# A change to a kernel

A Trainium2 kernel in raw Bass. Each change is traced through the code before it is run; then its result is given, and at the end why.

## The inputs

The reference program's inputs, by name, type and shape:

~~~text
x: float32 [8, 1024, 512]
ctx_1024: float32 [8, 1024, 512]
L0_xattn_Wq: float32 [512, 512]
L0_xattn_bq: float32 [512]
L0_xattn_Wk: float32 [512, 512]
L0_xattn_bk: float32 [512]
L0_xattn_Wv: float32 [512, 512]
L0_xattn_bv: float32 [512]
L0_xattn_Wo: float32 [512, 512]
L0_xattn_bo: float32 [512]
L0_ffn_expert_sel: float32 [16, 512]
L0_ffn_keys: float32 [16, 512, 128]
L0_ffn_values: float32 [16, 128, 512]
L0_ffn_route_scale: float32 [1]
~~~

## The kernel

This version passes the check below. Parts that the changes do not touch are left out, as marked.

~~~python
from contextlib import ExitStack
import concourse.bass as bass
from concourse import mybir
ALU = mybir.AluOpType
ACT = mybir.ActivationFunctionType
F32 = mybir.dt.float32
F32R = mybir.dt.float32r
BF16 = mybir.dt.bfloat16
AX_X = mybir.AxisListType.X
P = 128
B, SEQ, D = 8, 1024, 512
HEADS, DK = 16, 32
C = D // P
NT = SEQ // P
HG = P // DK
TILES = C * NT
GROUP = NT * HG
UNITS = C * GROUP
HALF = SEQ // 2
NE, TOPK = 16, 4
BLK = 512
NB = B * SEQ // BLK
TB = BLK // P
EPS = 1e-5
SCALE = 1.0 / float(DK) ** 0.5
MASKED = -1e30
BIG = 3e38
CREDIT = 64
# ... lines 29 to 39 stand in the diff
class Steps:
    def __init__(self, items):
        self.items = items
        self.total = {}
        self.ordinal = {}
        self.seen = {}
        for it in items:
            self.seen[it] = dict(self.total)
            self.total[it[0]] = self.total.get(it[0], 0) + 1
            self.ordinal[it] = self.total[it[0]]
class Count:
    def __init__(self, steps, before):
        self.steps, self.before = steps, before
# ... lines 53 to 59 left out
def project_steps(par, prepare_next, load_next):
# ... lines 61 to 67 left out
    items, waiting = [("load", par)] if load_next else [], []
    for n, job in enumerate(jobs):
        for it in at.pop(n, []) + [("job", *job)]:
            items.append(it)
            if it[0] == "job":
                for earlier in waiting:
                    items += leave(earlier)
# ... lines 75 to 78 left out
    items = [("load", 0), ("load", 1)]
    for t in range(TB):
        items += [("ln_stats", 0, t), ("ln_rstd", 0, t), ("ln_apply", 0, t)]
        for what in ("tc", "tx"):
            items += [("job", what, 0, t)] + leave((what, 0, t))
    return Steps(items + [("settle",)])
def attention_steps(mine, after, ahead):
    at = {}
    def put(slot, *steps):
        at.setdefault(slot, []).extend(steps)
    def exists(n):
        return mine if n >= 0 else after
    if mine:
        if not after:
# ... lines 93 to 99 stand in the diff
        put(5, ("res_bias", 0))
        put(9, ("res_bias", 1))
        for t in range(NT):
            s0 = 6 + 2 * OUT_PIECES * t
            for piece in range(OUT_PIECES):
                put(s0 + 2 * piece, ("out", t, piece))
            put(s0 + 2 * OUT_PIECES, ("out_evac", t), ("store", t))
# ... lines 107 to 112 stand in the diff
            if mine:
                items += [("score", s)]
            if s % 2 and exists(s - 3):
# ... lines 116 to 131 stand in the diff
def prepare(par, t):
    return [("ln3_stats", par, t), ("ln3_rstd", par, t), ("ln3_apply", par, t)]
ROUTE = ("logits", "logits_evac", "logits_turn", "sigmoid", "choose", "weigh", "gates_turn", "gates_evac")
def block_steps(par, last):
    at = {}
    if not last:
        for t in range(TB):
            at.setdefault(t, []).extend(prepare(1 - par, t))
            at.setdefault(t + 1, []).append(("turn2", 1 - par, t))
            at.setdefault(t + 2, []).append(("turn2_evac", 1 - par, t))
        for n, kind in enumerate(ROUTE):
            at.setdefault(TB + 2 + n, []).append((kind, 1 - par))
    items = [] if last else [("load_x2", 1 - par)]
    for e in range(NE):
        if e + 1 < NE:
            items += [("gate", par, e + 1), ("hidden", par, e + 1)]
        elif not last:
# ... lines 149 to 152 left out
def first_block_steps():
    items = [("load_x2", 0)]
    for t in range(TB):
        items += prepare(0, t) + [("turn2", 0, t), ("turn2_evac", 0, t)]
    return Steps(items + [(kind, 0) for kind in ROUTE] + [("gate", 0, 0), ("hidden", 0, 0)])
def build_kernel(nc, x, ctx_in, wq, bq, wk, bk, wv, bv, wo, bo, sel, keys, values, route_scale, out):
    xf = x.rearrange("b s d -> (b s) d")
    cf = ctx_in.rearrange("b s d -> (b s) d")
    outf = out.rearrange("b s d -> (b s) d")
    x2f = nc.dram_tensor("x2_scratch", (B * SEQ, D), F32, kind="Internal").ap()
    qk_scratch = {q: nc.dram_tensor(f"{q}_scratch", (2, D, B * SEQ), F32, kind="Internal").ap() for q in "qk"}
    v_scratch = nc.dram_tensor("v_scratch", (B * SEQ, D), F32, kind="Internal").ap()
    with ExitStack() as whole:
        def sem(name):
            return whole.enter_context(nc.semaphore(name))
        psum = [whole.enter_context(nc.psum_tensor(f"bank{i}", [P, 512], F32)) for i in range(8)]
        def wait_alone(eng, semaphore, value):
            eng.wait_ge(semaphore, value)
            if not isinstance(value, int) and eng.engine in waited:
                eng.sem_inc(waited[eng.engine], 1)
        def rounds_of(first, steady, final, count):
            def rounds(eng, walk):
                def before(b):
                    return lambda k: b * steady.total.get(k, 0) + first.total.get(k, 0)
                walk(first, Count(first, lambda k: 0), 0, True)
                with eng.Fori(0, count) as b:
                    walk(steady, Count(steady, before(b)), b, False)
                walk(final, Count(final, before(count)), count, False)
            return rounds
        waited = {nc.gpsimd.engine: sem("pool_waited"), nc.vector.engine: sem("dve_waited"),
                  nc.sync.engine: sem("sp_waited"), nc.tensor.engine: sem("pe_waited")}
        stats_done, rstd_done, xn_ready = sem("stats_done"), sem("rstd_done"), sem("xn_ready")
        job_full, job_hi, job_free = sem("job_full"), sem("job_hi"), sem("job_free")
        scores, masked, exped = sem("scores"), sem("masked"), sem("exped")
        inverted, normed = sem("inverted"), sem("normed")
        transposed, pt_by_act, pt_by_dve = sem("transposed"), sem("pt_by_act"), sem("pt_by_dve")
        pv_done, o_hi, o_free = sem("pv_done"), sem("o_hi"), sem("o_free")
# ... lines 190 to 209 left out
        credits = [stats_done, rstd_done, xn_ready, job_full, job_hi, job_free, *qk_stored, *v_stored,
                   scores, masked, exped, inverted, normed, transposed, pt_by_act, pt_by_dve, pv_done, o_hi,
                   o_free, out_full, out_free, res_ready, *stored, *out_stored,
# ... lines 213 to 219 left out
        ident = whole.enter_context(nc.sbuf_tensor("ident", [P, P], F32))
        ident_bf = whole.enter_context(nc.sbuf_tensor("ident_bf", [P, P], BF16))
        pick = whole.enter_context(nc.sbuf_tensor("pick", [P, NE], BF16))
        half_neg = whole.enter_context(nc.sbuf_tensor("half_neg", [P, 1], F32))
        scale_col = whole.enter_context(nc.sbuf_tensor("scale_col", [P, 1], F32))
        with ExitStack() as attention:
            wo_w = [attention.enter_context(nc.sbuf_tensor(f"wo_{n}", [P, C, D], F32R)) for n in ("hi", "lo")]
            bias_o = attention.enter_context(nc.sbuf_tensor("bias_o", [P, D], F32))
            window = attention.enter_context(nc.sbuf_tensor("window", [P, 3 * P], F32))
            with ExitStack() as phase1:
                def sb(name, shape, dt=F32):
                    return phase1.enter_context(nc.sbuf_tensor(name, shape, dt))
                w = {n: [sb(f"w{n}_{part}", [P, C, D], F32R) for part in ("hi", "lo")] for n in "qkv"}
# ... lines 233 to 235 left out
                with nc.sbuf_tensor("w_raw", [P, 4, C, D], F32) as w_raw, nc.Block() as block:
                    @block.sync
                    def _(sp):
                        for n, src in enumerate((wq, wk, wv, wo)):
                            sp.dma_start(w_raw[:, n], src.rearrange("(c p) n -> p c n", p=P)).then_inc(got_weight, 16)
                        for n, src in (("q", bq), ("k", bk)):
                            sp.dma_start(bias[n][:], src.rearrange("(c p) -> p c", p=P),
# ... lines 243 to 248 left out
                    def _(act):
                        act.wait_ge(got_weight, 64)
                        for n, name in enumerate("qkvo"):
                            act.copy(w[name][0][:], w_raw[:, n]).then_inc(weight_hi, 1)
                    @block.vector
                    def _(dve):
                        for n, name in enumerate("qkvo"):
# ... lines 256 to 259 left out
                    def _(pool):
# ... lines 261 to 265 left out
                        pool.memset(window[:], 0.0).then_inc(pool_own, 1)
# ... lines 267 to 276 left out
                        pool.affine_select(out=window[:], in_=window[:], compare_op=ALU.is_ge, fill=MASKED, base=0,
                                           pattern=[[1, 3 * P]], channel_multiplier=-1).then_inc(pool_own, 1)
                        pool.wait_ge(pool_own, 10)
                        pool.affine_select(out=window[:], in_=window[:], compare_op=ALU.is_ge, fill=MASKED,
# ... lines 281 to 287 left out
                x_t = [[sb(f"x_t{par}_{n}", [P, C, BLK], F32R) for n in ("hi", "lo")] for par in range(2)]
                c_t = [[sb(f"c_t{par}_{n}", [P, C, BLK], F32R) for n in ("hi", "lo")] for par in range(2)]
# ... lines 290 to 297 left out
                behind_turns = len(evacs) - 1 - evacs.index(("tx", 1, TB - 1))
                def job_bank(n, job):
                    return psum[(n.steps.ordinal[("job", *job)] - 1) % NBANK]
                def qk_slot(par, g, q):
                    number = (par * C + g) * 2 + "qk".index(q)
                    return number, number % NSTAGE
                with nc.Block() as block:
                    @block.sync
                    def _(sp):
                        def walk(steps, n, b, is_first):
                            base = b * (2 * BLK) if isinstance(b, int) else sp.snap(b * (2 * BLK))
                            for it in steps.items:
                                kind, args = it[0], it[1:]
                                if kind == "load":
# ... lines 312 to 316 left out
                                    for dst, src in ((x_in, xf), (c_in, cf)):
                                        sp.dma_start(dst[par][:], src[bass.ds(at, BLK), :].rearrange(
                                            "(t p) d -> p t d", p=P)).then_inc(got_in[par], 16)
                                elif kind == "store" and args[0] == "qk":
                                    _, par, g, q = args
                                    _, slot = qk_slot(par, g, q)
                                    wait_alone(sp, job_free, n.upto(("evac", *args)))
                                    sp.dma_start(qk_scratch[q][:, g * P:g * P + P, bass.ds(base + par * BLK, BLK)
                                                               ].rearrange("a p n -> p a n"),
                                                 qk_stage[:, slot].bitcast(F32)).then_inc(qk_stored[slot], 16)
# ... lines 327 to 347 left out
                    def _(act):
                        def walk(steps, n, b, is_first):
                            for it in steps.items:
                                kind, args = it[0], it[1:]
                                if kind != "round":
                                    continue
                                bank = job_bank(n, args)
                                if args[0] == "qk":
                                    _, par, g, q = args
                                    number, slot = qk_slot(par, g, q)
                                    act.wait_ge(qk_stored[slot], b * (16 * 4 * C // NSTAGE)
                                                + (CREDIT + 16 * (number // NSTAGE)))
                                    act.wait_ge(job_full, n.upto(("job", *args)))
                                    act.activation(qk_stage[:, slot, 0, :], bank[:], ACT.Identity,
                                                   bias=bias[q][:, g:g + 1]).then_inc(job_hi, 1)
                                else:
                                    what, par, t = args
                                    dst = (x_t if what == "tx" else c_t)[par][0]
                                    act.wait_ge(job_full, n.upto(("job", *args)))
                                    act.copy(dst[:, :, t * P:t * P + P],
                                             bank[:].rearrange("p (c n) -> p c n", c=C)).then_inc(job_hi, 1)
                        rounds1(act, walk)
                    @block.vector
                    def _(dve):
                        def walk(steps, n, b, is_first):
# ... lines 373 to 378 left out
                            for it in steps.items:
# ... lines 380 to 394 left out
                                elif kind == "evac" and args[0] == "qk":
                                    _, par, g, q = args
                                    _, slot = qk_slot(par, g, q)
                                    wait_alone(dve, job_hi, n.upto(("round", *args)))
                                    dve.scalar_tensor_tensor(out=qk_stage[:, slot, 1, :], in0=job_bank(n, args)[:],
                                                             scalar=bias[q][:, g:g + 1],
                                                             in1=qk_stage[:, slot, 0, :].bitcast(F32),
# ... lines 402 to 409 left out
                                elif kind == "evac":
                                    what, par, t = args
                                    hi, lo = (x_t if what == "tx" else c_t)[par]
                                    wait_alone(dve, job_hi, n.upto(("round", *args)))
                                    dve.tensor_tensor(lo[:, :, t * P:t * P + P],
                                                      job_bank(n, args)[:].rearrange("p (c n) -> p c n", c=C),
                                                      hi[:, :, t * P:t * P + P].bitcast(F32),
# ... lines 417 to 419 left out
                    def _(pe):
                        def walk(steps, n, b, is_first):
                            for it in steps.items:
# ... lines 423 to 425 left out
                                if kind != "job":
                                    continue
                                bank = job_bank(n, args)
                                pe.wait_ge(job_free, n.before("evac") + (CREDIT + n.steps.ordinal[it] - NBANK))
                                if args[0] == "tx":
                                    _, par, t = args
                                    pe.wait_ge(xn_ready, n.upto(("ln_apply", par, t)))
                                    for c in range(C):
                                        last = pe.transpose(bank[:, c * P:c * P + P],
                                                            x_norm[:, t % 2, c * P:c * P + P], ident[:])
                                elif args[0] == "tc":
# ... lines 437 to 440 left out
                                    for c in range(C):
                                        last = pe.transpose(bank[:, c * P:c * P + P],
                                                            c_in[par][:, t, c * P:c * P + P], ident[:])
                                elif args[0] == "qk":
                                    _, par, g, q = args
                                    src = (x_t if q == "q" else c_t)[par]
                                    if g == 0 and q == "q":
                                        pe.wait_ge(job_free, n.ahead("evac", it, behind_turns))
                                    for m, (c, a, s) in enumerate([(c, a, s) for c in range(C) for a, s in PRODUCTS]):
                                        last = pe.matmul(bank[:], w[q][a][:, c, g * P:g * P + P], src[s][:, c, :],
                                                         start=(m == 0), stop=(m == 3 * C - 1))
                                else:
                                    _, par, t = args
                                    for m, (c, s, a) in enumerate([(c, s, a) for c in range(C) for s, a in PRODUCTS]):
                                        last = pe.matmul(bank[:], c_t[par][s][:, c, t * P:t * P + P],
                                                         w["v"][a][:, c, :], start=(m == 0), stop=(m == 3 * C - 1))
                                last.then_inc(job_full, 1)
                        rounds1(pe, walk)
            with ExitStack() as phase2:
                def sb(name, shape, dt=F32):
                    return phase2.enter_context(nc.sbuf_tensor(name, shape, dt))
                stack = {q: [sb(f"stack_{q}{i}", [P, HG, SEQ], F32R) for i in range(2)] for q in "qk"}
                v_group = [sb(f"v_group{i}", [P, NT, P]) for i in range(2)]
                neg_scores = sb("neg_scores", [P, NSM, 3 * P])
                neg_max, row_sum, row_inv = sb("neg_max", [P, RING]), sb("row_sum", [P, RING]), sb("row_inv", [P, RING])
                probs = sb("probs", [P, RING, 3 * P])
                probs_t = sb("probs_t", [P, NQT, HG, 3 * P])
# ... lines 468 to 474 stand in the diff
                        walk(attention_steps(True, True, True), b)
                    walk(attention_steps(True, True, False), B - 1)
                    walk(attention_steps(False, True, False), B)
                def done(b, per_batch, number):
                    return b * per_batch + (CREDIT + number + 1)
                def keys_of(t):
                    return (P if t == 0 else 0), (2 * P if t == NT - 1 else 3 * P)
                def unit(u):
# ... lines 483 to 498 stand in the diff
                    return o_new[part][:, g, cols] if g < 2 else o_t[part][:, g, cols]
                with nc.Block() as block:
                    @block.sync
                    def _(sp):
                        def walk(items, b):
                            here = b * SEQ if isinstance(b, int) else sp.snap(b * SEQ)
                            for it in items:
                                kind, args = it[0], it[1:]
                                if kind == "load_qk":
                                    g = args[0]
                                    token = here + SEQ * (g // C)
                                    wait_alone(sp, scores, done(b, UNITS, (g - 1) * GROUP - 1))
                                    f0 = g % C * P
                                    for q, parts_of in (("q", (0, 0, 1)), ("k", (0, 1, 0))):
                                        for row, part in enumerate(parts_of):
                                            src = qk_scratch[q][part, f0:f0 + P, bass.ds(token, SEQ)]
                                            sp.dma_start(stack[q][g % 2][DK * row:DK * row + DK].bitcast(F32),
                                                         src.rearrange("(h p) n -> p h n", p=DK)
                                                         ).then_inc(got_qk[g % 2], 16)
# ... lines 518 to 524 stand in the diff
                                                 ).then_inc(got_v[g % 2], 16)
                                elif kind == "o_move":
                                    wait_alone(sp, o_free, done(b, 2 * C, 3))
                                    wait_alone(sp, out_full, done(b, NT, -1))
                                    for part in range(2):
                                        sp.dma_start(o_t[part][:, 0:2, :].bitcast(F32),
                                                     o_new[part][:].bitcast(F32)).then_inc(o_moved, 16)
                                elif kind == "load_res":
                                    t = args[0]
                                    wait_alone(sp, stored[t % 2], b * (8 * NT) + (CREDIT + 16 * (t // 2) - 8 * NT))
                                    sp.dma_start(res[:, t % 2, :], xf[bass.ds(here + (t * P - SEQ), P), :]
                                                 ).then_inc(got_res[t % 2], 16)
                                elif kind == "store":
                                    t = args[0]
                                    wait_alone(sp, out_free, done(b, NT, t - NT))
# ... lines 540 to 542 left out
                        for s in stored:
                            sp.wait_ge(s, CREDIT + 8 * NT * B)
                    @block.gpsimd
                    def _(pool):
                        def walk(items, b):
                            for it in items:
                                kind, args = it[0], it[1:]
                                if kind == "norm":
                                    u = args[0]
                                    g, t, h = unit(u)
                                    lo, hi = keys_of(t)
                                    p = probs[:, u % RING, lo:hi]
                                    wait_alone(pool, inverted, done(b, UNITS // 2, u // 2))
                                    pool.tensor_scalar(p, p, row_inv[:, u % RING:u % RING + 1], 1.0,
                                                       ALU.mult, ALU.mult).then_inc(normed, 1)
                                elif kind == "res_bias":
                                    t = args[0]
                                    wait_alone(pool, got_res[t % 2], b * (8 * NT) + (16 * (t // 2 + 1) - 8 * NT))
# ... lines 561 to 564 left out
                    def _(act):
                        def walk(items, b):
                            for it in items:
                                kind, args = it[0], it[1:]
                                if kind == "score":
                                    u = args[0]
                                    g, t, h = unit(u)
                                    lo, hi = keys_of(t)
                                    act.wait_ge(transposed, done(b, UNITS, u - RING))
                                    act.wait_ge(masked, done(b, UNITS, u))
                                    act.activation(probs[:, u % RING, lo:hi], neg_scores[:, u % NSM, lo:hi], ACT.Exp,
                                                   bias=neg_max[:, u % RING:u % RING + 1], scale=-1.0,
                                                   accum_out=row_sum[:, u % RING:u % RING + 1]).then_inc(exped, 1)
                                elif kind == "turn" and args[0] % 2 == 0:
                                    move_turned(act, args[0], b)
                                elif kind == "o_evac":
                                    g, half = args
                                    if g not in (0, 1):
                                        act.wait_ge(out_full, done(b, NT, (half - 1) * (NT // 2) - 1 - (
# ... lines 584 to 591 stand in the diff
                        def walk(items, b):
                            for it in items:
                                kind, args = it[0], it[1:]
                                if kind == "score":
                                    u = args[0]
                                    g, t, h = unit(u)
                                    lo, hi = keys_of(t)
# ... lines 599 to 605 stand in the diff
                                elif kind == "invert":
                                    u = 2 * args[0]
                                    wait_alone(dve, normed, done(b, UNITS, u + 1 - RING))
                                    wait_alone(dve, exped, done(b, UNITS, u + 1))
                                    dve.reciprocal(row_inv[:, u % RING:u % RING + 2],
                                                   row_sum[:, u % RING:u % RING + 2]).then_inc(inverted, 1)
                                elif kind == "turn" and args[0] % 2 == 1:
                                    move_turned(dve, args[0], b)
# ... lines 614 to 620 stand in the diff
                                    t = args[0]
                                    wait_alone(dve, res_ready, done(b, NT, t - NT))
                                    wait_alone(dve, out_full, done(b, NT, t - NT))
                                    dve.tensor_tensor(res[:, t % 2, :], out_bank[:], res[:, t % 2, :],
                                                      ALU.add).then_inc(out_free, 1)
                        rounds2(dve, walk)
                    @block.tensor
                    def _(pe):
                        def walk(items, b):
                            for it in items:
                                kind, args = it[0], it[1:]
                                if kind == "score":
                                    u = args[0]
                                    g, t, h = unit(u)
# ... lines 635 to 644 stand in the diff
                                elif kind == "turn":
# ... lines 646 to 683 stand in the diff
                                    bank = out_bank
                                    if piece == 0:
                                        pe.wait_ge(o_moved, b * 32)
                                        pe.wait_ge(o_free, done(b, 2 * C, t // (NT // 2) - 2))
                                        pe.wait_ge(out_free, done(b, NT, t - NT - 1))
                                    products = [(c, a, v) for c in range(C) for a, v in PRODUCTS]
                                    per_piece = 3 * C // OUT_PIECES
                                    for m in range(piece * per_piece, (piece + 1) * per_piece):
                                        c, a, v = products[m]
                                        last = pe.matmul(bank[:], o_t[a][:, c, t * P:t * P + P], wo_w[v][:, c, :],
                                                         start=(m == 0), stop=(m == 3 * C - 1))
                                    if piece == OUT_PIECES - 1:
                                        last.then_inc(out_full, 1)
                        def diagonal(pieces, first_col, count):
                            ap = pieces[:, :, first_col:first_col + P]
                            if count == 1:
                                return ap
                            steps_ = [list(d) for d in ap.ap]
                            steps_[1][0] -= P
                            return bass.AP(tensor=ap.tensor, offset=ap.offset, ap=steps_)
                        rounds2(pe, walk)
        with ExitStack() as phase3:
            def sb(name, shape, dt=F32):
                return phase3.enter_context(nc.sbuf_tensor(name, shape, dt))
            keys_w = [sb(f"keys_{n}", [P, NE, C, P], F32R) for n in ("hi", "lo")]
            values_w = [sb(f"values_{n}", [P, NE, D], F32R) for n in ("hi", "lo")]
            sel_w = [sb(f"sel_{n}", [P, C, P], F32R) for n in ("hi", "lo")]
            with nc.sbuf_tensor("w_stage", [P, 2, 2048], F32) as w_stage, \
                    nc.sbuf_tensor("sel_raw", [NE, D], F32) as sel_raw:
# ... lines 713 to 719 left out
                with nc.Block() as block:
                    @block.sync
                    def _(sp):
                        sp.dma_start(sel_raw[:], sel).then_inc(got_weight, 16)
                        for n, (what, e) in enumerate(loads):
                            if n >= 2:
                                sp.wait_ge(split_lo, n - 1)
                            dst = w_stage[:, n % 2, :]
                            if what == "keys":
                                src = keys[e:e + per_load].rearrange("e (c p) h -> p (e c) h", p=P)
                                dst = dst.rearrange("p (ec h) -> p ec h", h=P)
                            else:
                                src = values[e:e + per_load].rearrange("e h n -> h e n")
                                dst = dst.rearrange("p (e n) -> p e n", n=D)
                            sp.dma_start(dst, src).then_inc(got_stage[n % 2], 16)
                    @block.scalar
                    def _(act):
                        for n in range(len(loads)):
                            act.wait_ge(got_stage[n % 2], 16 * (n // 2 + 1))
                            act.copy(target(n, 0), w_stage[:, n % 2, :]).then_inc(split_hi, 1)
                    @block.vector
                    def _(dve):
# ... lines 742 to 745 left out
                        turned = psum[0][:, 0:C * NE].rearrange("p (c e) -> p c e", c=C)
# ... lines 747 to 755 left out
                    def _(pe):
                        pe.wait_ge(got_weight, 80)
                        for c in range(C):
                            last = pe.transpose(psum[0][:, c * NE:c * NE + NE], sel_raw[:, c * P:c * P + P],
                                                ident[0:NE, 0:NE])
                        last.then_inc(sel_turned, 1)
# ... lines 762 to 764 left out
            x2_t = [[sb(f"x2_t{par}_{n}", [P, C, BLK], F32R) for n in ("hi", "lo")] for par in range(2)]
            gated_f = sb("gated_f", [P, 2, BLK])
            gated_w = [sb(f"gated_{n}", [P, 2, BLK], F32R) for n in ("hi", "lo")]
# ... lines 768 to 774 left out
            row = sb("row", [P, 4, TB])
            gates = sb("gates", [P, 3, TB, NE])
            parts = sb("parts", [P, TB, 3 * NE], BF16)
            out_bank, hidden_bank, gate_bank, misc_bank = psum[0:4], psum[4:6], psum[6], psum[7]
# ... lines 779 to 783 left out
            with nc.Block() as block:
# ... lines 785 to 815 left out
                def _(act):
                    def walk(steps, n, b, is_first):
                        for it in steps.items:
                            kind, args = it[0], it[1:]
                            if kind == "gate":
# ... lines 821 to 823 left out
                                act.copy(gate_sb[:, e % 2, :], gate_bank[:]).then_inc(gate_ready, 1)
                            elif kind == "hidden":
# ... lines 826 to 828 left out
                                act.copy(gated_w[0][:, e % 2, :], gated_f[:, e % 2, :]).then_inc(gated_hi, 1)
                            elif kind == "turn2_evac":
                                par, t = args
                                act.wait_ge(turned2, n.upto(("turn2", par, t)))
                                act.copy(x2_t[par][0][:, :, t * P:t * P + P],
# ... lines 834 to 840 left out
                def _(dve):
# ... lines 842 to 846 left out
                    def walk(steps, n, b, is_first):
# ... lines 848 to 856 left out
                        for it in steps.items:
# ... lines 858 to 925 left out
                            elif kind == "final":
                                par, t = args
                                wait_alone(dve, value_done, n.upto(("value", par, NE - 1)))
                                dve.tensor_tensor(x2[par][:, t, :], out_bank[t][:], x2[par][:, t, :],
# ... lines 930 to 932 left out
                def _(pe):
                    def walk(steps, n, b, is_first):
                        for it in steps.items:
# ... lines 936 to 943 left out
                            elif kind == "hidden":
# ... lines 945 to 948 left out
                                for m, (c, a, m_x) in enumerate([(c, a, m_x) for c in range(C) for a, m_x in PRODUCTS]):
                                    last = pe.matmul(hidden_bank[e % 2][:], keys_w[a][:, e, c, :],
                                                     x2_t[par][m_x][:, c, :], start=(m == 0), stop=(m == 3 * C - 1))
                                last.then_inc(hidden_full, 1)
                            elif kind == "value":
# ... lines 954 to 956 left out
                                for t in range(TB):
                                    if e == 0:
                                        pe.wait_ge(finals, n.ahead("final", it, TB - 1 - t))
                                    for m, (a, v) in enumerate(PRODUCTS):
                                        last = pe.matmul(out_bank[t][:], gated_w[a][:, e % 2, t * P:t * P + P],
                                                         values_w[v][:, e, :], start=(e == 0 and m == 0),
                                                         stop=(e == NE - 1 and m == 2))
                                last.then_inc(value_done, 1)
                            elif kind == "turn2":
# ... lines 966 to 969 left out
                                for c in range(C):
                                    last = pe.transpose(misc_bank[:, c * P:c * P + P],
                                                        x2_norm[:, t % 2, c * P:c * P + P], ident[:])
                                last.then_inc(turned2, 1)
                            elif kind == "logits":
                                par = args[0]
                                pe.wait_ge(x2t_ready, n.ahead("turn2_evac", it))
                                for m, (c, a, m_x) in enumerate([(c, a, m_x) for c in range(C) for a, m_x in PRODUCTS]):
                                    last = pe.matmul(misc_bank[:], sel_w[a][:, c, :], x2_t[par][m_x][:, c, :],
                                                     start=(m == 0), stop=(m == 3 * C - 1))
                                last.then_inc(logits_done, 1)
                            elif kind == "logits_turn":
                                wait_alone(pe, logits_out, n.upto(("logits_evac", args[0])))
                                for t in range(TB):
                                    last = pe.transpose(misc_bank[:, t * NE:t * NE + NE],
                                                        logits_sb[:, t * P:t * P + P], ident[0:NE, 0:NE])
                                last.then_inc(logits_tok, 1)
                            elif kind == "gates_turn":
                                wait_alone(pe, gates_ready, n.upto(("weigh", args[0])))
                                turned = misc_bank[0:3 * NE, 0:BLK // 2].bitcast(BF16)
                                for t in range(TB):
                                    last = pe.transpose(turned[:, t * P:t * P + P], parts[:, t, :], ident_bf[:])
                                last.then_inc(gates_turned, 1)
# ... lines 993 to 1000 left out
    arrays, args = {}, []
# ... lines 1002 to 1009 left out
~~~

## The check

Each version is built for the chip and then run in the instruction-level simulator with its race detector on. The run must end, and the outputs must be finite and agree with the reference within bounds. A version can fail by a data race, a semaphore race, a deadlock, NaN or inf, wrong values, a read of memory that it has not written, or a refusal by the build. The simulator fills memory that was never written with NaN and refuses most reads of bytes that still belong to an earlier tile. The race detector takes semaphore waits and drains, with what follows from them, as order. Queue order serves between TensorE's matmuls and transposes, except in the row-tile case below; on another engine it does not order a compute instruction's write after an earlier compute instruction's read, whatever the distance. It also counts as data races, when nothing orders them, two engines on one PSUM bank and 32-partition quadrant, reads included; two matmuls from different row tiles of one tiling mode into one bank and quadrant; and two Pool instructions in which different Q7 cores both read or both write the same 16 partitions, the cores being counted from each operand's start partition. A wait on an engine's compute instruction covers its earlier compute instructions. Most reads of SBUF or PSUM bytes last written under another tensor's name are refused, padding included.

## Change 1, to the kernel above

~~~diff
--- before.py
+++ after.py
@@ -29,11 +29,15 @@
 LAG = 8
 RING = 16
 NSM = 4
-NSCORE = 3
+NBUF = 3
 NQT = 4
 NBANK = 8
 NSTAGE = 4
 PRODUCTS = ((0, 0), (0, 1), (1, 0))
+PV_STEPS = tuple((k, half, LAG + 1 + slot) for k, half, slot in (
+    (0, 0, 8), (1, 0, 12), (2, 0, 16), (3, 0, 20), (4, 0, 24),
+    (3, 1, 27), (4, 1, 28), (5, 1, 30), (6, 1, 32), (7, 1, 34)))
+PV_TOTAL = C * len(PV_STEPS)
 OUT_PIECES = 6
 LOAD_QK = 16 * 6
 LOAD_IN = 16 * 2
@@ -93,7 +97,7 @@
             put(-1, ("load_qk", 0), ("load_v", 0))
         for g in range(C if ahead else C - 1):
             put(g * GROUP, ("load_qk", g + 1))
-            put(g * GROUP + 12, ("load_v", g + 1))
+            put(g * GROUP + 13, ("load_v", g + 1))
         put(UNITS - 26, ("o_move",))
     if after:
         put(0, ("load_res", 0), ("load_res", 1))
@@ -107,6 +111,13 @@
             if t + 2 < NT:
                 put(s0 + 2 * OUT_PIECES, ("load_res", t + 2))
                 put(s0 + 2 * OUT_PIECES + 8, ("res_bias", t + 2))
+    for g in range(-1, C):
+        if exists(g):
+            for n, (k, half, slot) in enumerate(PV_STEPS):
+                if 0 <= g * GROUP + slot < UNITS:
+                    put(g * GROUP + slot, ("pv", g, k, half))
+                    if n + 1 == len(PV_STEPS) or PV_STEPS[n + 1][1] != half:
+                        put(g * GROUP + slot, ("o_evac", g, half))
     items = []
     for s in range(-1, UNITS):
         if s >= 0:
@@ -116,16 +127,6 @@
                 items += [("invert", (s - 3) // 2), ("norm", s - 3), ("norm", s - 2)]
             if exists(s - LAG):
                 items += [("turn", s - LAG)]
-            u = s - LAG - 2
-            if u % HG == HG - 1 and exists(u):
-                tile = u // HG
-                t = tile % NT
-                items += [("pv", k) for k in ([tile - 1] if t else []) + ([tile] if t == NT - 1 else [])]
-            u = s - LAG - 4
-            if u % HG == HG - 1 and exists(u):
-                g, t = divmod(u // HG, NT)
-                if t in (NT // 2 + 1, NT - 1):
-                    items += [("o_evac", g, 0 if t == NT // 2 + 1 else 1)]
         items += at.pop(s, [])
     assert not at
     return items
@@ -468,7 +469,7 @@
                 o_t = [sb(f"o_t_{n}", [P, C, SEQ], F32R) for n in ("hi", "lo")]
                 o_new = [sb(f"o_new_{n}", [P, 2, SEQ], F32R) for n in ("hi", "lo")]
                 res = sb("res", [P, 2, D])
-                score_bank, turn_bank, o_bank, out_bank = psum[0:NSCORE], psum[3:5], psum[5:7], psum[7]
+                score_bank, turn_bank, o_bank, out_bank = psum[0:NBUF], psum[NBUF:2 * NBUF], psum[6], psum[7]
                 def rounds2(eng, walk):
                     walk(attention_steps(True, False, True), 0)
                     with eng.Fori(1, B - 1) as b:
@@ -483,16 +484,25 @@
                     tile, h = divmod(u, HG)
                     g, t = divmod(tile, NT)
                     return g, t, h
+                def ring_slot(u):
+                    return u % UNITS % NBUF
+                def earlier_in_ring(u):
+                    return next(e for e in range(u - 1, u - 2 * NBUF, -1) if ring_slot(e) == ring_slot(u))
+                def pv_number(g, k, half):
+                    return g * len(PV_STEPS) + [step[:2] for step in PV_STEPS].index((k, half))
+                def last_reader(tile):
+                    g, t = divmod(tile, NT)
+                    return pv_number(g, min(t + 1, NT - 1, NT // 2 if t < NT // 2 else NT), t // (NT // 2))
                 def move_turned(eng, u, b):
                     g, t, h = unit(u)
                     lo, hi = keys_of(t)
-                    wait_alone(eng, pv_done, done(b, TILES, u // HG - NQT + 1))
+                    wait_alone(eng, pv_done, done(b, PV_TOTAL, last_reader(u // HG - NQT)))
                     wait_alone(eng, transposed, done(b, UNITS, u))
                     dst = probs_t[:, t % NQT, h, lo:hi]
                     if u % 2 == 0:
-                        eng.copy(dst, turn_bank[0][:, lo:hi]).then_inc(pt_by_act, 1)
+                        eng.copy(dst, turn_bank[ring_slot(u)][:, lo:hi]).then_inc(pt_by_act, 1)
                     else:
-                        eng.tensor_copy(dst, turn_bank[1][:, lo:hi]).then_inc(pt_by_dve, 1)
+                        eng.tensor_copy(dst, turn_bank[ring_slot(u)][:, lo:hi]).then_inc(pt_by_dve, 1)
                 def o_place(part, g, half):
                     g %= C
                     cols = slice(half * HALF, half * HALF + HALF)
@@ -518,7 +528,7 @@
                                 elif kind == "load_v":
                                     g = args[0]
                                     token = here + SEQ * (g // C)
-                                    wait_alone(sp, pv_done, done(b, TILES, (g - 1) * NT - 1))
+                                    wait_alone(sp, pv_done, done(b, PV_TOTAL, pv_number(g - 2, NT - 1, 1)))
                                     f0 = g % C * P
                                     sp.dma_start(v_group[g % 2][:], v_scratch[bass.ds(token, SEQ), f0:f0 + P
                                                                               ].rearrange("(t p) d -> p t d", p=P)
@@ -584,8 +594,8 @@
                                             0 if g > 0 else NT)))
                                     elif not (isinstance(b, int) and b == 0):
                                         act.wait_ge(o_moved, b * 32)
-                                    act.wait_ge(pv_done, done(b, TILES, g * NT + (NT // 2 if half == 0 else NT - 1)))
-                                    act.copy(o_place(0, g, half), o_bank[half][:]).then_inc(o_hi, 1)
+                                    act.wait_ge(pv_done, done(b, PV_TOTAL, pv_number(g, NT // 2 if half == 0 else NT - 1, half)))
+                                    act.copy(o_place(0, g, half), o_bank[:]).then_inc(o_hi, 1)
                         rounds2(act, walk)
                     @block.vector
                     def _(dve):
@@ -599,7 +609,7 @@
                                     wait_alone(dve, exped, done(b, UNITS, u - NSM))
                                     wait_alone(dve, scores, done(b, UNITS, u))
                                     dve.tensor_tensor_reduce(out=neg_scores[:, u % NSM, lo:hi],
-                                                             in0=score_bank[u % NSCORE][:, lo:hi], in1=window[:, lo:hi],
+                                                             in0=score_bank[ring_slot(u)][:, lo:hi], in1=window[:, lo:hi],
                                                              scale=-SCALE, scalar=BIG, op0=ALU.add, op1=ALU.min,
                                                              accum_out=neg_max[:, u % RING:u % RING + 1]
                                                              ).then_inc(masked, 1)
@@ -614,7 +624,7 @@
                                 elif kind == "o_evac":
                                     g, half = args
                                     wait_alone(dve, o_hi, done(b, 2 * C, 2 * g + half))
-                                    dve.tensor_tensor(o_place(1, g, half), o_bank[half][:],
+                                    dve.tensor_tensor(o_place(1, g, half), o_bank[:],
                                                       o_place(0, g, half).bitcast(F32),
                                                       ALU.subtract).then_inc(o_free, 1)
                                 elif kind == "out_evac":
@@ -635,10 +645,8 @@
                                     lo, hi = keys_of(t)
                                     if u % GROUP == 0:
                                         pe.wait_ge(got_qk[g % 2], b * (LOAD_QK * C // 2) + LOAD_QK * (g // 2 + 1))
-                                    earlier = u - NSCORE if u >= NSCORE else (u - UNITS) + (
-                                        UNITS - 1 - u) // NSCORE * NSCORE
-                                    pe.wait_ge(masked, done(b, UNITS, earlier))
-                                    pe.matmul(score_bank[u % NSCORE][:, lo:hi],
+                                    pe.wait_ge(masked, done(b, UNITS, earlier_in_ring(u)))
+                                    pe.matmul(score_bank[ring_slot(u)][:, lo:hi],
                                               stack["q"][g % 2][0:3 * DK, h, t * P:t * P + P],
                                               stack["k"][g % 2][0:3 * DK, h, (t - 1) * P + lo:(t - 1) * P + hi],
                                               start=True, stop=True).then_inc(scores, 1)
@@ -646,38 +654,34 @@
                                     u = args[0]
                                     g, t, h = unit(u)
                                     lo, hi = keys_of(t)
-                                    moved = pt_by_act if u % 2 == 0 else pt_by_dve
-                                    pe.wait_ge(moved, done(b, UNITS // 2, u // 2 - 1))
+                                    earlier = earlier_in_ring(u)
+                                    moved = pt_by_act if earlier % 2 == 0 else pt_by_dve
+                                    pe.wait_ge(moved, done(b, UNITS // 2, earlier // 2))
                                     pe.wait_ge(normed, done(b, UNITS, u))
                                     for col in range(lo, hi, P):
-                                        last = pe.transpose(turn_bank[u % 2][:, col:col + P],
+                                        last = pe.transpose(turn_bank[ring_slot(u)][:, col:col + P],
                                                             probs[:, u % RING, col:col + P], ident[:])
                                     last.then_inc(transposed, 1)
                                 elif kind == "pv":
-                                    g, k = divmod(args[0], NT)
-                                    last_tile = g * NT + min(k + 1, NT - 1)
+                                    g, k, half = args
+                                    q0 = max(k - 1, half * NT // 2)
+                                    q1 = min(k + 2, (half + 1) * NT // 2)
                                     for moved in (pt_by_act, pt_by_dve):
-                                        pe.wait_ge(moved, done(b, UNITS // 2, (last_tile + 1) * HG // 2 - 1))
-                                    if k == 0 or k == NT // 2 - 1:
-                                        half = 0 if k == 0 else 1
-                                        pe.wait_ge(o_free, done(b, 2 * C, 2 * g - 2 + half))
+                                        pe.wait_ge(moved, done(b, UNITS // 2, (g * NT + q1) * HG // 2 - 1))
+                                    begins = (k, half) in ((0, 0), (NT // 2 - 1, 1))
+                                    if begins:
+                                        pe.wait_ge(o_free, done(b, 2 * C, 2 * g + half - 1))
                                     if k == 0:
                                         pe.wait_ge(got_v[g % 2], b * (16 * C // 2) + 16 * (g // 2 + 1))
-                                    for half in range(2):
-                                        q0 = max(k - 1, half * NT // 2)
-                                        q1 = min(k + 2, (half + 1) * NT // 2)
-                                        if q0 >= q1:
-                                            continue
-                                        begins = k == 0 or (half == 1 and k == NT // 2 - 1)
-                                        for h in range(HG):
-                                            pieces = probs_t[:, q0 % NQT:q0 % NQT + q1 - q0, h, :]
-                                            first_col = (k - q0 + 1) * P
-                                            moving = diagonal(pieces, first_col, q1 - q0)
-                                            col = (q0 * P) % HALF
-                                            out_cols = o_bank[half][DK * h:DK * h + DK, col:col + (q1 - q0) * P]
-                                            last = pe.matmul(out_cols.rearrange("p (q n) -> p q n", n=P),
-                                                             v_group[g % 2][:, k, h * DK:(h + 1) * DK], moving,
-                                                             start=begins, stop=True, skip_group_check=True)
+                                    for h in range(HG):
+                                        pieces = probs_t[:, q0 % NQT:q0 % NQT + q1 - q0, h, :]
+                                        first_col = (k - q0 + 1) * P
+                                        moving = diagonal(pieces, first_col, q1 - q0)
+                                        col = (q0 * P) % HALF
+                                        out_cols = o_bank[DK * h:DK * h + DK, col:col + (q1 - q0) * P]
+                                        last = pe.matmul(out_cols.rearrange("p (q n) -> p q n", n=P),
+                                                         v_group[g % 2][:, k, h * DK:(h + 1) * DK], moving,
+                                                         start=begins, stop=True, skip_group_check=True)
                                     last.then_inc(pv_done, 1)
                                 elif kind == "out":
                                     t, piece = args
~~~

### Trace

1. Hunks in order.
 - NSCORE becomes NBUF = 3; PV_STEPS and PV_TOTAL are new.
 - load_v moves from slot 12 to 13 of each group.
 - pv and o_evac come from a table.
 - turn_bank becomes psum[3:6] and o_bank becomes psum[6] alone.
 - ring_slot, earlier_in_ring, pv_number and last_reader are new.
 - move_turned uses pv_done in a new numbering and three turn banks.
 - load_v's wait and both o_evac sides are renumbered onto the single bank.
 - PE: the score wait is rewritten, turn waits on `earlier_in_ring`, and pv is split per half.

2. The table. C=4, NT=8, GROUP=32, UNITS=128, LAG=8. Slots within a group: (0,0) 17, (1,0) 21, (2,0) 25, (3,0) 29, (4,0) 33, (3,1) 36, (4,1) 37, (5,1) 39, (6,1) 41, (7,1) 43. PV_TOTAL = 40. Evacuations sit at 33 (half 0) and 43 (half 1).
 For g=3, slots 113 to 125 fall in its own round. 129 and later are skipped there and return next round as g=-1 at slots 1, 4, 5, 7, 9, 11. So 4+6 = 10 steps, each issued once; the guard `0 <= g * GROUP + slot < UNITS` splits them. The evacuations of g=-1 come at 1 and 11. All puts lie in -1..127, so `assert not at` holds. Issue order equals pv_number order, since group g ends at 43 and g+1 begins at 49.

3. Are all key and query pairs covered? Half 0 has queries 0 to 3, with keys 0 to 4; k=4 gives q0=3, q1=4, first_col 256. Half 1 begins at k=3 with q0=4, q1=5, first_col 0. (6,1) has q0=5, q1=8, ring slots 1..3 of NQT=4. No slice wraps: (5,1) takes 0..2, (2,0) 1..3, (7,1) 2..3. Every query gets its neighbours.

4. Accumulation bits with one bank. `begins` is true for (0,0) and (3,1), with one matmul per h, each in its own 32-partition quadrant. The Trainium skill's PSUM page says such a start clears the bits of the whole bank in the written quadrants, and that later unflagged writes overwrite clear columns and add to set ones. (0,0) writes columns 0..255; (1,0) then covers 0..383, adding on the first 256 and overwriting the rest. (3,1) clears half 0's bits, then (4,1) writes 0..255. No group is open in the other half at that time, provided half 0 has been evacuated; step 5 tests this.

5. o_bank hand-over. Half 0 waits `done(b, 2 * C, 2 * g + half - 1)` = index 2g-1, which is (g-1, half 1). Half 1 waits index 2g, which is (g, half 0). DVE's o_free follows its o_hi wait, hence ACT's read. ACT waits pv_number(g,4,0) = 10g+4 or (g,7,1) = 10g+9, the last writers of each half. PE, ACT and DVE therefore never share the bank unordered. For g=0, b=0, index -1 gives 64, the credit.

6. Can the slot 36 wait deadlock? PE stands at (3,1) until DVE's slot 33 evacuation. DVE first needs scores 33, exped up to 31 and turn 25, which PE issued by slot 33. ACT needs masked 33 and pv (4,0). PE's score 36 precedes the wait and needs only masked 33, which DVE does before its evacuation. ACT's g=2 half 0 also needs out_full for t=3, issued by slot 52, against slot 97; half 1 needs t=7, issued at slot 100, against 107. No cycle appears.

7. probs_t reuse. Tile T waits for the last reader of T-4. Readers of t=0 end at k=1 (index 1), t=1 at 2, t=2 at 3, t=3 at (4,0) index 4, t=4 at (5,1) index 7, t=5 at 8, t=6 and t=7 at 9. The `min(t + 1, NT - 1, NT // 2 if t < NT // 2 else NT)` yields exactly these.
 Could that stall? Tile 7's unit 28 is turned at slot 36 and needs slot 33. Tile 8's unit 32 is turned at slot 40 and needs (5,1) at 39, only one slot apart, but PE issues 39 first. Tiles 4, 5 and 6 are turned at 24, 28 and 32, against 21, 25 and 29. Negative tiles: T-4=-4 gives pv_number(-1,5,1) = -3, and done(0,40,-3) = 62, below the credit 64; at b=1 it is 102, the 38th of the previous batch.

8. Data arrival for pv. `(g * NT + q1) * HG // 2 - 1` for (0,0), g=0, is 3: units 0..7, turned by slot 15, against 17. For (6,1): index 15, unit 31 turned at 39, against 41. For g=-1, q1=4 it is -9, the matching tail of the previous batch. Both engines are waited on.

9. Ring of three. u=3 gives earlier 0. At the boundary, 127 is slot 1, 126 slot 0, 125 slot 2; so u=0 gives -2, u=1 gives -1, u=2 gives -3. The range reaches u-5, enough for u=2. The old score formula gave the same: u=0 → -128+126 = -2. For turns, `moved = pt_by_act if earlier % 2 == 0` picks the engine of the earlier unit; index -3//2 = -2 is unit 125's index 62 of 64. Unit -8 gives earlier -11, index -6, unit 117's index 58. PE overwrites a bank only after its only reader. The move of u-3 belongs to slot u+5, before PE's slot u+8, so the wait can be met. Since PE waits on the other engine's semaphore, the question is whether the same-engine wait is missed; each bank has one reader per use, so it is not.

10. Banks: scores 0..2, turns 3..5, o_bank 6, out_bank 7. They are disjoint; all are [P,512] F32 and turns use 384 columns. Row tiles: pv takes K=128 and is alone in bank 6 with distinct column tiles.

11. v_group. load_v(g+1) waits pv_number(g-1,7,1). At g=0 that is -1, whose issue is at slot 11, before SP's slot 13. load_v(4) at 109 waits the group 2 step issued at 107. load_v(0) gives -11, so 54, met by the credit. The got_v wait sits at (0,0), always within its own round; later steps follow it on PE. g=-1 reads v_group[1], group 3's.

12. Downstream: out (t=0) at slot 6 waits o_free -2, evacuated at slot 1; t=4 at slot 54 waits -1, evacuated at 11. o_move at 102 waits index 3, evacuated at 75. The hazard on o_t c=3 half 0 at slot 1 is covered by out_full -13, which is t=3 of the batch before the one being evacuated.

13. Names: PV_STEPS uses LAG and PV_TOTAL uses C, both defined above; `step[:2]` tuples match `(k, half)`. The unprinted lines cannot be searched for old names. Operands are the same kinds as before, and SBUF does not grow.

14. Weighing. No fault was met. The riskiest access is PE's (3,1) start on the shared bank 6 while half 0 is being read, closed by `pe.wait_ge(o_free, done(b, 2 * C, 2 * g + half - 1))`. Next comes the third turn bank at the batch boundary, closed by earlier_in_ring. The forecast is a pass.

Verdict before the run: it passes the check (chance of passing: 92 in 100).

### Result

The version passed the check.

## Why change 1 passed

A near version failed with a data race:

~~~text
PsumBankConflict: PSUM bank conflict (core 0): DVE READ(all_banks) and the earlier PE WRITE(all_banks) both use PSUM bank 2, partitions 0-31, and nothing orders them: the earlier instruction is PE instruction #2833 and engine DVE is only synchronized with PE instructions through #2825.
Prior Instruction I-9306 :  PE Matmult out=[dt.float32@all_banks_set+1408:[[4096, 128], [1, 128]]] in=[dt.float32@ident_set:[[128, 128], [1, 128]], dt.float32@probs_set+1024:[[6144, 128], [1, 128]]] start_tensor_calc=True stop_tensor_calc=True is_transpose=True tile_size=(128, 128) tile_position=(0, 0)  update:S[transposed]++1
[cut]
~~~

From that version to this one (the hunks that bear on the fault; 9 others are left out):

~~~diff
--- before.py
+++ after.py
@@ -166,6 +167,5 @@
         def sem(name):
             return whole.enter_context(nc.semaphore(name))
-        all_banks = whole.enter_context(nc.psum_tensor("all_banks", [P, 8, 512], F32))
-        psum = [all_banks[:, i, :] for i in range(8)]
+        psum = [whole.enter_context(nc.psum_tensor(f"bank{i}", [P, 512], F32)) for i in range(8)]
         def wait_alone(eng, semaphore, value):
             eng.wait_ge(semaphore, value)
@@ -470,5 +470,5 @@
                 o_new = [sb(f"o_new_{n}", [P, 2, SEQ], F32R) for n in ("hi", "lo")]
                 res = sb("res", [P, 2, D])
-                score_bank, turn_bank, o_bank, out_bank = psum[0:NBUF], psum[3:5], psum[5:7], psum[7]
+                score_bank, turn_bank, o_bank, out_bank = psum[0:NBUF], psum[NBUF:2 * NBUF], psum[6], psum[7]
                 def rounds2(eng, walk):
                     walk(attention_steps(True, False, True), 0)
@@ -489,20 +489,19 @@
                 def earlier_in_ring(u):
                     return next(e for e in range(u - 1, u - 2 * NBUF, -1) if ring_slot(e) == ring_slot(u))
-                def turn_place(u, first, last):
-                    if ring_slot(u) < NBUF - 1:
-                        bank = turn_bank[ring_slot(u)]
-                        return bank[:, 0:3 * P].rearrange("p (c n) -> p c n", n=P)[:, first:last, :]
-                    return all_banks[:, first:last, 3 * P:4 * P]
+                def pv_number(g, k, half):
+                    return g * len(PV_STEPS) + [step[:2] for step in PV_STEPS].index((k, half))
+                def last_reader(tile):
+                    g, t = divmod(tile, NT)
+                    return pv_number(g, min(t + 1, NT - 1, NT // 2 if t < NT // 2 else NT), t // (NT // 2))
                 def move_turned(eng, u, b):
                     g, t, h = unit(u)
                     lo, hi = keys_of(t)
-                    wait_alone(eng, pv_done, done(b, TILES, u // HG - NQT + 1))
+                    wait_alone(eng, pv_done, done(b, PV_TOTAL, last_reader(u // HG - NQT)))
                     wait_alone(eng, transposed, done(b, UNITS, u))
-                    dst = probs_t[:, t % NQT, h, lo:hi].rearrange("p (c n) -> p c n", n=P)
-                    src = turn_place(u, lo // P, hi // P)
+                    dst = probs_t[:, t % NQT, h, lo:hi]
                     if u % 2 == 0:
-                        eng.copy(dst, src).then_inc(pt_by_act, 1)
+                        eng.copy(dst, turn_bank[ring_slot(u)][:, lo:hi]).then_inc(pt_by_act, 1)
                     else:
-                        eng.tensor_copy(dst, src).then_inc(pt_by_dve, 1)
+                        eng.tensor_copy(dst, turn_bank[ring_slot(u)][:, lo:hi]).then_inc(pt_by_dve, 1)
                 def o_place(part, g, half):
                     g %= C
@@ -661,32 +660,27 @@
                                     pe.wait_ge(normed, done(b, UNITS, u))
                                     for col in range(lo, hi, P):
-                                        last = pe.transpose(turn_place(u, col // P, col // P + 1)[:, 0, :],
+                                        last = pe.transpose(turn_bank[ring_slot(u)][:, col:col + P],
                                                             probs[:, u % RING, col:col + P], ident[:])
                                     last.then_inc(transposed, 1)
                                 elif kind == "pv":
-                                    g, k = divmod(args[0], NT)
-                                    last_tile = g * NT + min(k + 1, NT - 1)
+                                    g, k, half = args
+                                    q0 = max(k - 1, half * NT // 2)
+                                    q1 = min(k + 2, (half + 1) * NT // 2)
                                     for moved in (pt_by_act, pt_by_dve):
-                                        pe.wait_ge(moved, done(b, UNITS // 2, (last_tile + 1) * HG // 2 - 1))
-                                    if k == 0 or k == NT // 2 - 1:
-                                        half = 0 if k == 0 else 1
-                                        pe.wait_ge(o_free, done(b, 2 * C, 2 * g - 2 + half))
+                                        pe.wait_ge(moved, done(b, UNITS // 2, (g * NT + q1) * HG // 2 - 1))
+                                    begins = (k, half) in ((0, 0), (NT // 2 - 1, 1))
+                                    if begins:
+                                        pe.wait_ge(o_free, done(b, 2 * C, 2 * g + half - 1))
                                     if k == 0:
                                         pe.wait_ge(got_v[g % 2], b * (16 * C // 2) + 16 * (g // 2 + 1))
-                                    for half in range(2):
-                                        q0 = max(k - 1, half * NT // 2)
-                                        q1 = min(k + 2, (half + 1) * NT // 2)
-                                        if q0 >= q1:
-                                            continue
-                                        begins = k == 0 or (half == 1 and k == NT // 2 - 1)
-                                        for h in range(HG):
-                                            pieces = probs_t[:, q0 % NQT:q0 % NQT + q1 - q0, h, :]
-                                            first_col = (k - q0 + 1) * P
-                                            moving = diagonal(pieces, first_col, q1 - q0)
-                                            col = (q0 * P) % HALF
-                                            out_cols = o_bank[half][DK * h:DK * h + DK, col:col + (q1 - q0) * P]
-                                            last = pe.matmul(out_cols.rearrange("p (q n) -> p q n", n=P),
-                                                             v_group[g % 2][:, k, h * DK:(h + 1) * DK], moving,
-                                                             start=begins, stop=True, skip_group_check=True)
+                                    for h in range(HG):
+                                        pieces = probs_t[:, q0 % NQT:q0 % NQT + q1 - q0, h, :]
+                                        first_col = (k - q0 + 1) * P
+                                        moving = diagonal(pieces, first_col, q1 - q0)
+                                        col = (q0 * P) % HALF
+                                        out_cols = o_bank[DK * h:DK * h + DK, col:col + (q1 - q0) * P]
+                                        last = pe.matmul(out_cols.rearrange("p (q n) -> p q n", n=P),
+                                                         v_group[g % 2][:, k, h * DK:(h + 1) * DK], moving,
+                                                         start=begins, stop=True, skip_group_check=True)
                                     last.then_inc(pv_done, 1)
                                 elif kind == "out":
~~~

The change could most easily have broken in where the third transposed unit lands. Eight PSUM banks hold three score banks, the out bank and the output accumulators. This version makes room by shrinking `o_bank` to `psum[6]`, so `turn_bank` is `psum[NBUF:2 * NBUF]`, banks 3 to 5, and no turn shares a bank with a score.

The near version kept two turn banks and two `o_bank`s. For `ring_slot(u)` of 2 it returned `all_banks[:, first:last, 3 * P:4 * P]`, the last 128 columns of banks 0 to 2, which are the score banks. The message shows it: the PE transpose writes offset 1408 = 2*512 + 384, which is bank 2, incrementing `transposed`. The DVE read is not printed. It is likely the score read of `score_bank`, whose `scores` wait covers the score matmul but not this later transpose; DVE was synchronized only through PE #2825, the write being #2833.

The deciding rule is bank by 32-partition quadrant, not columns. It comes from the message and the check, and the PSUM skill page agrees: disjoint columns of one bank still collide, and the chip raises an error.

The single accumulator bank is kept in turn by `pe.wait_ge(o_free, done(b, 2 * C, 2 * g + half - 1))`.

The trace in hindsight. The forecast was right. 

Step 10 decided it: scores 0..2, turns 3..5, `o_bank` 6, `out_bank` 7, disjoint, which is exactly what the near version lacked. Steps 5 and 9 close the other two risks, the single accumulator bank and the ring of three at the batch boundary; their indices (2g-1 and 2g; -2, -1 and -3 for units 0 to 2) recount correctly. Step 14 ranked bank 6 first and the third turn bank second, while the near version's run failed over where the third turn unit was placed.

Step 13 left the search for old names open because lines are left out; the pass settles that for the build and the simulator.

To carry over. When a PSUM ring gains a slot, write down the bank of every live buffer: free columns of a bank that another engine reads are not free space when nothing orders the two engines' accesses, because conflicts count by bank and 32-partition quadrant.
